# A change to a kernel

A Trainium2 kernel in raw Bass. Each change is traced through the code before it is run; then its result is given, and at the end why.

## The inputs

From the reference program:

~~~python
kernel_name = 'mk_early_fusion_d1_tok_img256_r4_9ddec7'
~~~

The reference program's inputs, by name, type and shape:

~~~text
x: float32 [8, 3, 64, 64]
txt: float32 [8, 77, 64]
L0_tok_ln1_g: float32 [192]
L0_tok_ln1_b: float32 [192]
L0_tok_W1: float32 [192, 64]
L0_tok_b1: float32 [64]
L0_tok_ln2_g: float32 [64]
L0_tok_ln2_b: float32 [64]
L0_tok_Wp1: float32 [64, 64]
L0_tok_bp1: float32 [64]
L0_tok_lnp_g: float32 [64]
L0_tok_lnp_b: float32 [64]
L0_tok_Wp2: float32 [64, 64]
L0_tok_bp2: float32 [64]
L0_attn_x_mix: float32 [6, 64]
L0_attn_W_r: float32 [64, 64]
L0_attn_W_k: float32 [64, 64]
L0_attn_W_v: float32 [64, 64]
L0_attn_W_o: float32 [64, 64]
L0_attn_A_w: float32 [64, 64]
L0_attn_B_w: float32 [64, 64]
L0_attn_b_w: float32 [64]
L0_attn_A_a: float32 [64, 64]
L0_attn_B_a: float32 [64, 64]
L0_attn_b_a: float32 [64]
L0_attn_A_g: float32 [64, 128]
L0_attn_B_g: float32 [128, 64]
L0_attn_k_k: float32 [64]
L0_attn_k_a: float32 [64]
L0_attn_r_k: float32 [64]
L0_attn_gn_w: float32 [64]
L0_attn_gn_b: float32 [64]
L0_ffn_Wg: float32 [64, 8]
L0_ffn_bg: float32 [8]
L0_ffn_bias: float32 [8]
L0_ffn_W1: float32 [8, 64, 128]
L0_ffn_b1: float32 [8, 128]
L0_ffn_W2: float32 [8, 128, 64]
L0_ffn_b2: float32 [8, 64]
~~~

## The kernel

This version passes the check below. Parts that the changes do not touch are left out, as marked.

~~~python
from contextlib import ExitStack
import numpy as np
import concourse.bass as bass
from concourse import mybir
F32 = mybir.dt.float32
F32R = mybir.dt.float32r
ALU = mybir.AluOpType
ACT = mybir.ActivationFunctionType
AX = mybir.AxisListType
P = 128
D = 64
BATCH = 8
G = 2
J = 4
C = 32
# ... lines 16 to 20 left out
NIMG = IMG // C
NTXT = -(-TXT // C)
NCH = 3 * NIMG + NTXT
NU = 1 + NIMG + NTXT
E = 8
EH = 128
T = 3
# ... lines 28 to 40 left out
CONST, NCONST = columns(("ident", P), ("masks", 2 * P), ("suffix", P), ("m1", P),
# ... lines 42 to 50 left out
ARC, NARC = columns(("OV", P), ("H", J * D), ("GW", P), ("GB", P), ("T", J * P), ("Rf", G * P))
BLK = J * D
def constants():
# ... lines 54 to 72 left out
    t[:, CONST["fold"]] = np.tile(np.eye(D), (2, 1))
# ... lines 74 to 79 left out
def build(nc, patches, text, consts, pick, rows, cols, tokw, attw, w1, w2, out):
    ctx = ExitStack()
    with ctx:
# ... lines 83 to 100 left out
        def pairs(ap):
            return ap.rearrange("p (g d) -> p g d", g=2)
        ident = const("ident")
# ... lines 104 to 139 left out
        RR = two("RR", [P, G, D])
# ... lines 141 to 143 left out
        MM = SQ
# ... lines 145 to 148 left out
        LVHA = [two(f"LVHA{i}_", [P, 2, G, D]) for i in range(2)]
        HAT = two("HAT", [P, 3, G, D])
        BP = [two(f"BP{i}_", [P, G, D]) for i in range(2)]
        KP = two("KP", [P, G, D])
        FAB = [two(f"FAB{i}_", [P, 4, P]) for i in range(2)]
# ... lines 154 to 159 left out
        EJ = [two(f"EJ{i}_", [P, J]) for i in range(2)]
        BL = two("BL", [P, G, BLK + P])
        UW = [t[:, :, :].rearrange("p g (w d) -> p g w d", w=2) for t in PI]
        UB = [t[:, :, :, :].rearrange("p g w t -> p g (w t)").rearrange("p g (j d) -> p g j d", j=J) for t in LKT]
# ... lines 164 to 171 stand in the diff
        XHL = [sb(f"XHL{i}", [P, Q, P], F32R) for i in range(GROUPS)]
        CF = sb("CF", [P, GROUPS * Q, E])
        st2 = sb("st2", [P, Q, 6])
# ... lines 175 to 179 left out
        OGT = P0[:, :, :].rearrange("p i c -> p (i c)")[:, Q * D:Q * D + T * P].rearrange("p (c t) -> p c t", c=T)
# ... lines 181 to 201 left out
        PS = ctx.enter_context(nc.psum_tensor("PS", [P, 8, 512], F32))
        def sems(names):
            return [sem(n) for n in names.split()]
        l_patch, l_text, l_ident, l_const, l_pick, l_rows, l_cols, l_tokw, l_attw, l_w1, l_w2 = sems(
# ... lines 206 to 209 left out
        memsets, xtr_ready, xt_dve, xt_act, w_rounded, w_rest, pick_ready, mix_ready, aab_ready, xhd_ready = sems(
# ... lines 211 to 218 left out
        (lvov_ready, lv_ready, uw_ready, uwc_ready, vb_ready, ub_ready, de_ready, fold_ready, hov_ready, hoc_ready,
         t_ready,
         lrb_ready, bpb_ready, bp_ready, rr_ready, k2_ready, gb_ready, blocks, dve1, pool1) = sems(
# ... lines 222 to 226 left out
        s_ready, ops_ready, sps_ready, oo_ready = sems("s_ready ops_ready sps_ready oo_ready")
        (mv2_ready, rs2_ready, og_ready, ogt_ready, ogtc_ready, att_ready, mv3_ready, rs3_ready, xn_ready,
         x1_ready, rank_ready, xr_ready, xd_ready, x2t_ready, xhl_ready, lg_ready, ls_ready, pex_ready,
         cf_ready, cr_ready, cp_ready, ct_ready, ctc_ready) = sems(
# ... lines 231 to 248 left out
        SLOT = [0, 1, 2, 1, 2, 1] + list(range(NU - NTXT, NU))
        HQ = [2 * (k % NIMG) for k in range(3 * NIMG)] + [2 * NIMG + 2 * t for t in range(NTXT)]
        def skip(*_):
# ... lines 252 to 258 stand in the diff
            return PS[:, 6 + s, :] if r else bank(s, 1)
        DONE = {u: 2 * r + s + 1 for r, us in enumerate(SLOTS) for s, u in enumerate(us)}
        LAST = NU - 1
        NX = E * NU
        STEPS = NCH - 1
# ... lines 264 to 509 stand in the diff
            back(4, 3)
            front(5, 2)
            back(5, 0)
            fold(4)
            front(5, 3)
            back(5, 1)
            tail()
            back(5, 2)
            back(5, 3)
            fold(5)
        @block.sync
        def _(sp):
            sp.dma_start(PT[:, :, :], patches).then_inc(l_patch, 16)
            sp.dma_start(KC[:, 0:P], consts[:, 0:P]).then_inc(l_ident, 16)
            sp.dma_start(KC[:, P:], consts[:, P:]).then_inc(l_const, 16)
            sp.dma_start(AW[:, :], attw).then_inc(l_attw, 16)
            sp.dma_start(W1raw, w1).then_inc(l_w1, 16)
# ... lines 527 to 534 left out
        def _(pool):
# ... lines 536 to 545 left out
            def rsqrt0(i, tiles):
                t = slice(tiles.start, tiles.stop)
                pool.wait_ge(var_ready, i + 1)
                c0.link(nc.gpsimd.tensor_scalar(rs0[:, t, :], mv0[:, t, 1:2], EPS, None, ALU.add))
                nc.gpsimd.tensor_tensor(rs0[:, t, :], rs0[:, t, :], half[:, 0:len(tiles)].unsqueeze(2), ALU.pow)\
                    .then_inc(rs_ready, 1)
            def patch():
# ... lines 553 to 565 stand in the diff
                t = ARCH[:, :, ARC["T"]].rearrange("p u (j g d) -> p u j g d", j=J, g=G)
                for u in range(1, LAST):
                    nc.gpsimd.memset(t[0:D, u, :, 1, :], 0.0)
                c0.link(nc.gpsimd.memset(ARCH[0:D, :, w.start + P:w.stop], 0.0))
                for u in range(1, LAST):
# ... lines 571 to 576 stand in the diff
                nc.gpsimd.tensor_tensor(WgH[:, E:2 * E], AW[:, ATTW["Wg"]], WgH[:, 0:E].bitcast(F32), ALU.subtract)\
                    .then_inc(lo_ready, 1)
            def image(i):
                if i % 2 == 0:
                    rsqrt0(2 + i // 2, IMAGE)
# ... lines 582 to 585 left out
            def proj(r, s):
                pool.wait_ge(sgt_ready, 2 * r + (s + 1))
                nc.gpsimd.tensor_scalar(SG[s][:, :], SG[s][:, :], 0.5, 0.5, ALU.mult, ALU.add)\
                    .then_inc(sg_ready, 1)
            def lora(r, s):
# ... lines 591 to 598 left out
            def cum(r, s):
                pool.wait_ge(l_const, 16)
                pool.wait_ge(rk_ready, 2 * r + (s + 1))
                for g in range(G):
                    last = block(VB[s][:, g, :, :], RK[s][:, g, 2:3, :])
                last.then_inc(vb_ready, 1)
            def gates(r, s):
# ... lines 606 to 616 left out
            def fuse(r, s):
# ... lines 618 to 620 left out
                    nc.gpsimd.tensor_tensor(DE[s], const("fold").unsqueeze(1).to_broadcast([P, J, D]),
                                            EJ[r % 2][s][:, :].unsqueeze(2).to_broadcast([P, J, D]), ALU.mult)\
# ... lines 623 to 628 left out
                pool.wait_ge(hoc_ready, 2 * r + (s + 1))
                pool.wait_ge(lv_ready, 2 * r + (s + 1))
                arch = ARCH[:, u, :]
                ov = arch[:, ARC["OV"]]
                if u == 0:
                    nc.gpsimd.tensor_tensor(arch[:, ARC["H"]], arch[:, ARC["H"]], HO[s][:, P:], ALU.add)
                    nc.gpsimd.tensor_tensor(OO[:, 0:G, :].rearrange("p g d -> p (g d)"), ov, HO[s][:, 0:P], ALU.add)\
                        .then_inc(hov_ready, 1)
                elif u == LAST:
                    nc.gpsimd.tensor_tensor(ov, ov, HO[s][:, 0:P], ALU.add).then_inc(hov_ready, 1)
                else:
                    both = arch[:, ARC["OV"].start:ARC["H"].stop]
                    nc.gpsimd.tensor_tensor(both, both, HO[s][:, :], ALU.add).then_inc(hov_ready, 1)
            c2 = Chain(pool, pool2)
            def rsqrt(mv, ve, rs, eps, done):
                c2.link(nc.gpsimd.tensor_scalar(ve[:, :, :], mv[:, :, 1:2], eps, None, ALU.add))
                nc.gpsimd.tensor_tensor(rs[:, :, :], ve[:, :, :], half[:, 0:Q].unsqueeze(2), ALU.pow)\
                    .then_inc(done, 1)
            def stats(i):
                pool.wait_ge(mv2_ready, i + 1)
                rsqrt(mv2, ve2, rs2, GN_EPS, rs2_ready)
# ... lines 650 to 657 stand in the diff
            act.dma_start(HT[:, 4:10, :], text).then_inc(l_text, 16)
            act.dma_start(CL[:, :], cols).then_inc(l_cols, 16)
            act.dma_start(RW[:, :], rows.partition_broadcast(P)).then_inc(l_rows, 16)
            act.dma_start(TW[:, :], tokw).then_inc(l_tokw, 16)
            act.dma_start(pickraw, pick).then_inc(l_pick, 16)
            def texts():
                act.wait_ge(xtr_ready, 1)
                src = PS[:, 0:2, :].rearrange("p b n -> p (b n)").rearrange("p (q j c) -> p q j c", j=J, c=C)
                for u, q in ((3, 0), (4, 2), (5, 4)):
                    copy(XT[D:P, u, :, :, 1:C], src[D:P, q:q + 2, :, 0:C - 1])
                for u, q in ((4, 0), (5, 2)):
                    last = copy(XT[D:P, u, :, :, 0:1], src[D:P, q:q + 2, :, C - 1:C])
                last.then_inc(xt_act, 1)
            def factors():
                act.wait_ge(l_pick, 16)
                act.wait_ge(zeros, 1)
                copy(PK[0:2 * E, 0:E * P], pickraw).then_inc(pick_ready, 1)
# ... lines 675 to 678 left out
                copy(W1h[:, :], W1raw).then_inc(w_rounded, 1)
            def image(i):
# ... lines 681 to 683 left out
                if i == 5:
# ... lines 685 to 691 left out
                    last.then_inc(xt_act, 1)
            def proj(r, s):
# ... lines 694 to 702 left out
            def lora(r, s):
                act.wait_ge(za_ready, 2 * r + (s + 1))
                nc.scalar.activation(TA[s][:, :, :], ZA[s][:, :, :], ACT.Tanh, scale=0.5).then_inc(ta_ready, 1)
                act.wait_ge(wg_ready, 2 * r + (s + 1))
                nc.scalar.activation(TWd[s][:, :, :], wide(r, s)[:, 0:2 * G * D].rearrange(
                    "p (g w d) -> p g w d", g=G, w=2)[:, :, 0, :], ACT.Tanh, scale=0.5).then_inc(tw_ready, 1)
            def cum(r, s):
# ... lines 710 to 717 left out
            def hats(r, s):
                act.wait_ge(ft_ready, 2 * r + (s + 1))
                copy(FAB[r % 2][s][:, :, :].rearrange("p w t -> p (w t)"), bank(s, 0)).then_inc(ftc_ready, 1)
            def turn(r, s):
                act.wait_ge(p1t_ready, 2 * r + (s + 1))
                copy(PI[s][:, :, :].rearrange("p g t -> p (g t)"), bank(s, 0)[:, 0:G * P]).then_inc(p1_ready, 1)
            def tlt(r, li, s):
                if li < 3:
                    act.wait_ge(pp_ready[s], level(r, li, 3))
                    copy(PI[s][:, :, :].rearrange("p g t -> p (g t)"), bank(s, 2)[:, 0:G * P])\
                        .then_inc(pu_ready[s], 1)
                act.wait_ge(qq_ready[s], level(r, li, 4))
                copy(QT[s][:, :, :].rearrange("p g t -> p (g t)"), bank(s, 1)[:, 0:G * P]).then_inc(q_ready[s], 1)
            def apply(r, s):
                act.wait_ge(lvov_ready, 2 * r + (s + 1))
                copy(ARCH[:, SLOTS[r][s], ARC["OV"].start:ARC["H"].stop], bank(s, 1)[:, P:4 * P])
                copy(LVHA[r % 2][s][:, 0, :, :], pairs(bank(s, 1)[:, 0:P])).then_inc(lv_ready, 1)
            def out(r, s):
                act.wait_ge(uw_ready, 2 * r + (s + 1))
                copy(UW[s].rearrange("p g w d -> p (g w d)"), bank(s, 2)[:, 0:2 * P]).then_inc(uwc_ready, 1)
            def fuse(r, s):
                act.wait_ge(fold_ready, 2 * r + (s + 1))
                if r:
                    act.wait_ge(hov_ready, 2 * (r - 1) + (s + 1))
                kept = P if SLOTS[r][s] == LAST else P + BLK
                copy(HO[s][:, 0:kept], bank(s, 2)[:, 0:kept]).then_inc(hoc_ready, 1)
            def heads(i):
                act.wait_ge(ogt_ready, i + 1)
                copy(OGT[:, :, :].rearrange("p c t -> p (c t)"), PS[:, OUT_BANK[i], 0:T * P]).then_inc(ogtc_ready, 1)
            def split(i):
                act.wait_ge(xn_ready, i + 1)
                copy(XD[:, :, 0, :], XN[:, :, :]).then_inc(xr_ready, 1)
            def feat(i, h):
                act.wait_ge(x2t_ready, 2 * i + h + 1)
                copy(XHL[i][:, h * HALF:(h + 1) * HALF, :].rearrange("p q t -> p (q t)"),
                     PS[:, FFN_BANK[i], 0:HALF * P])\
                    .then_inc(xhl_ready, 1)
            def rank(i):
                act.wait_ge(ls_ready, i + 1)
                nc.scalar.activation(PX[:, :, :], LS[:, :, :], ACT.Exp).then_inc(pex_ready, 1)
            def parts(i):
                act.wait_ge(cf_ready, i + 1)
                copy(CP[:, :, 0, :].bitcast(F32R), CF[:, i * Q:(i + 1) * Q, :]).then_inc(cr_ready, 1)
            def weights(i, h):
                act.wait_ge(ct_ready, 2 * i + h + 1)
                copy(CT[i % 2][0:2 * E, h * HALF * P:(h + 1) * HALF * P], PS[0:2 * E, FFN_BANK[i], 0:HALF * P])\
                    .then_inc(ctc_ready, 1)
            def front(u, p):
# ... lines 766 to 772 left out
            def back(u, p):
# ... lines 774 to 778 left out
                copy(YS[:, :], PS[:, Y_BANK, 0:HALF * P]).then_inc(ys_ready, 1)
            run(texts=texts, factors=factors, image=image, proj=proj, lora=lora, cum=cum, hats=hats, turn=turn,
                apply=apply, tlt=tlt, out=out, fuse=fuse, heads=heads, split=split, feat=feat, rank=rank, parts=parts, weights=weights,
                front=front, back=back)
        @block.vector
        def _(dve):
            V = nc.vector
            TT, TS, STT = V.tensor_tensor, V.tensor_scalar, V.scalar_tensor_tensor
# ... lines 787 to 809 left out
            def patch():
# ... lines 811 to 815 left out
            def texts():
# ... lines 817 to 819 left out
                TS(mix[0:D, :], col("mix")[0:D, :], -1.0, 1.0, ALU.mult, ALU.add)
                V.tensor_copy(mix[D:P, :], col("mix")[D:P, :])
                TS(kaH[:, :], RW[:, ROWS["k_a"]], 0.5, None, ALU.mult)
                TT(gbias[:, :], RW[:, ROWS["bg"]], RW[:, ROWS["bias"]], ALU.add)
                c0.link(TS(lnpH[:, :], CL[:, COLS["lnp_g"].start:COLS["lnp_b"].stop], 0.5, None, ALU.mult))
                dve.wait_ge(tr_ready, 1)
                for h in range(2):
# ... lines 827 to 833 stand in the diff
                       ALU.mult)
                TS(Wlora[:, 0:D], AW[:, ATTW["A_w"]], mix[:, 1:2], None, ALU.mult)
                TS(Wlora[:, D:D + P], AW[:, ATTW["A_g"]], mix[:, 5:6], None, ALU.mult)
                dve.wait_ge(xtr_ready, 1)
                src = PS[:, 0:2, :].rearrange("p b n -> p (b n)").rearrange("p (q j c) -> p q j c", j=J, c=C)
                for u, q in ((3, 0), (4, 2), (5, 4)):
                    last = V.tensor_copy(XT[0:D, u, :, :, :], src[0:D, q:q + 2, :, :])
                last.then_inc(xt_dve, 1)
# ... lines 842 to 849 left out
            def image(i):
# ... lines 851 to 859 left out
                if i == 1:
                    TS(nT0[:, :, :], features, col("ln2_g"), col("ln2_b"), ALU.mult, ALU.add).then_inc(nt_ready, 1)
                if i == 3:
                    TS(nT0[:, :, :], features, lnpH[:, 0:1], lnpH[:, 1:2], ALU.mult, ALU.add).then_inc(zh_ready, 1)
                    dve.wait_ge(zh_ready, 1)
                    dve.wait_ge(zt_ready, 1)
                    STT(nT0[:, :, :], th0[:, :, :], 1.0, nT0[:, :, :], ALU.add, ALU.mult).then_inc(nt_ready, 1)
# ... lines 867 to 870 left out
                if i == 5:
# ... lines 872 to 876 left out
                    last.then_inc(xt_dve, 1)
# ... lines 878 to 881 left out
            def proj(r, s):
                dve.wait_ge(rk_ready, 2 * r + (s + 1))
                TT(ZA[s][:, :, :], RK[s][:, :, 3, :], row("b_a"), ALU.add).then_inc(za_ready, 1)
                kk[s] = c1.mark(TT(KK[s][:, :, :], RK[s][:, :, 1, :], row("k_k"), ALU.mult))
                c1.wait(kk[s])
                c1.link(TT(SQ[s][:, :, :], KK[s][:, :, :], KK[s][:, :, :], ALU.mult))
                V.tensor_reduce(SS[s][:, :, :], SQ[s][:, :, :], AX.X, ALU.add).then_inc(ss_ready, 1)
            def lora(r, s):
                dve.wait_ge(tw_ready, 2 * r + (s + 1))
                TS(LW[s][:, :, :], TWd[s][:, :, :], DECAY / 2, DECAY / 2, ALU.mult, ALU.add).then_inc(w_ready, 1)
            def cum(r, s):
# ... lines 893 to 904 left out
                mm = c1.mark(TT(MM[s][:, :, :], RR[s][:, :, :], K2[s][:, :, :], ALU.mult))
                c1.wait(kn[s])
                b2[s] = c1.mark(STT(B2[s][:, :, :], TA[s][:, :, :], 1.0, KN[s][:, :, :], ALU.add, ALU.mult))
                c1.wait(mm)
                bon[s] = c1.mark(V.tensor_reduce(BON[s][:, :, :], MM[s][:, :, :], AX.X, ALU.add))
            def hats(r, s):
# ... lines 911 to 918 left out
                TT(HAT[s][:, 2, :, :], K2[s][:, :, :], NN[s][:, :, :], ALU.mult).then_inc(hat_ready, 1)
                STT(BP[r % 2][s][:, :, :], B2[s][:, :, :], 0.5, EXs[:, 2, :, :], ALU.mult, ALU.mult)\
                    .then_inc(bp_ready, 1)
            def gates(r, s):
# ... lines 923 to 932 left out
                TT(kept[:, :, ARC["GB"]].rearrange("p u (g d) -> p (u g) d", g=G), gate, VBN[s][:, :, :],
                   ALU.mult).then_inc(gb_ready, 1)
            def products(r, s):
                dve.wait_ge(l_const, 16)
                dve.wait_ge(l_ident, 16)
                masks = const("masks")
# ... lines 939 to 943 left out
                TT(QT[s][:, :, :], AT[s][:, :, :], twice(const("m1")), ALU.mult).then_inc(q_ready[s], 1)
            def keep(r, s):
                masks = const("masks")
# ... lines 947 to 953 left out
            def lt(r, li, s):
                dve.wait_ge(y_ready[s], level(r, li, 4))
                TT(YI[s][:, :, :], pairs(bank(s, 2)[:, 0:G * P]), twice(const(f"m{LEVELS[li]}")), ALU.mult)\
                    .then_inc(ysb_ready[s], 1)
            m = Chain(dve, dve2)
            def fuse(r, s):
# ... lines 960 to 964 left out
                for g in range(G):
                    rows_g = slice(g * D, (g + 1) * D)
                    last = TT(ARCH[rows_g, u, ARC["Rf"]][:, g * P:(g + 1) * P], bank(s, 1)[rows_g, BLK:BLK + P],
                              FAB[r % 2][s][rows_g, 1, :], ALU.add)
                if u != LAST:
                    dve.wait_ge(de_ready, len([v for v in DONE if v not in (0, LAST) and DONE[v] <= DONE[u]]))
                    t = ARCH[:, u, ARC["T"]].rearrange("p (j g d) -> p j g d", j=J, g=G)
                    for g in range(G):
                        rows_g = slice(g * D, (g + 1) * D)
                        last = TT(t[rows_g, :, g, :], bank(s, 1)[rows_g, 0:BLK].rearrange("p (j d) -> p j d", j=J),
                                  DE[s][rows_g, :, :], ALU.add)
                last.then_inc(t_ready, 1)
            def state(k):
                return ARCH[:, 0, ARC["H"]] if k == 1 else ST[k % 2][:, :]
            def step(k):
# ... lines 980 to 990 stand in the diff
                    last = V.bn_stats(st[:, q, :], src(q))
                m.link(last)
# ... lines 993 to 995 left out
            def arch(i, q, name):
                return pairs(ARCH[:, SLOT[i * T + q // G], ARC[name]])[:, q % G, :]
            def stats(i):
                dve.wait_ge(hov_ready, DONE[0])
                dve.wait_ge(oo_ready, (i + 1) * T - 1)
                variances_of(lambda q: OO[:, i * Q + q, :], st2, mv2, mv2_ready)
            def centre(i):
                dve.wait_ge(mv2_ready, i + 1)
                for q in range(Q):
                    last = STT(X1[:, q, :], OO[:, i * Q + q, :], mv2[:, q, 0:1], arch(i, q, "GW"),
                               ALU.subtract, ALU.mult)
                last.then_inc(x1_ready, 1)
            def heads(i):
                dve.wait_ge(x1_ready, i + 1)
                dve.wait_ge(rs2_ready, i + 1)
                for q in range(Q):
                    last = STT(OG[:, q, :], X1[:, q, :], rs2[:, q, :], arch(i, q, "GB"), ALU.mult, ALU.add)
                last.then_inc(og_ready, 1)
            def att(i):
                dve.wait_ge(att_ready, i + 1)
                for c in range(T):
                    h = HQ[i * T + c]
                    last = TT(H1[:, i * Q + G * c:i * Q + G * (c + 1), :], HT[:, h:h + G, :],
                              pairs(PS[:, OUT_BANK[i], c * P:(c + 1) * P]), ALU.add)
                m.link(last)
                variances_of(lambda q: H1[:, i * Q + q, :], st3, mv3, mv3_ready)
            def split(i):
                dve.wait_ge(mv3_ready, i + 1)
                m.link(TT(XN[:, :, :], H1[:, i * Q:(i + 1) * Q, :], mv3[:, :, 0:1].to_broadcast([P, Q, D]),
                          ALU.subtract))
                dve.wait_ge(rs3_ready, i + 1)
                TT(XN[:, :, :], XN[:, :, :], rs3[:, :, :].to_broadcast([P, Q, D]), ALU.mult).then_inc(xn_ready, 1)
            def rest(i):
                dve.wait_ge(xn_ready, i + 1)
                dve.wait_ge(xr_ready, i + 1)
                TT(XD[:, :, 1, :], XN[:, :, :], XD[:, :, 0, :].bitcast(F32), ALU.subtract).then_inc(xd_ready, 1)
            def per_tile(ap):
                return ap.to_broadcast([P, Q, E])
            def rank(i):
# ... lines 1035 to 1042 left out
                TT(LS[:, :, :], LG[:, :, :], per_tile(M1[:, :, :]), ALU.subtract).then_inc(ls_ready, 1)
# ... lines 1044 to 1049 left out
                V.tensor_reduce(RKs[:, :, :].unsqueeze(3), D2[:, :, :, :], AX.X, ALU.add).then_inc(rank_ready, 1)
            def choose(i):
                dve.wait_ge(rank_ready, i + 1)
                dve.wait_ge(pex_ready, i + 1)
                m.link(STT(PM[:, :, :], RKs[:, :, :], 2.0, PX[:, :, :], ALU.is_lt, ALU.mult))
                m.link(V.tensor_reduce(SM[:, :, :], PM[:, :, :], AX.X, ALU.add))
                m.link(V.reciprocal(RC[:, :, :], SM[:, :, :]))
                TT(CF[:, i * Q:(i + 1) * Q, :], PM[:, :, :], per_tile(RC[:, :, :]), ALU.mult).then_inc(cf_ready, 1)
            def parts(i):
                dve.wait_ge(cf_ready, i + 1)
                dve.wait_ge(cr_ready, i + 1)
                TT(CP[:, :, 1, :].bitcast(F32R), CF[:, i * Q:(i + 1) * Q, :], CP[:, :, 0, :], ALU.subtract)\
                    .then_inc(cp_ready, 1)
            def gated(x):
# ... lines 1064 to 1067 left out
                TT(HC[x % E], RL[x % len(RL)], PS[:, C_BANK[x % 2], 0:HALF * P], ALU.mult).then_inc(hc_done, 1)
            def front(u, p):
# ... lines 1070 to 1073 left out
            def tail():
                gated(NX - 1)
            def fold(u):
                dve.wait_ge(fin_ready, u + 1)
# ... lines 1078 to 1084 stand in the diff
        @block.tensor
        def _(pe):
            mm = nc.tensor.matmul
            def transpose(dst, src):
                return nc.tensor.transpose(dst, src, ident)
            def patch():
# ... lines 1091 to 1098 left out
            def texts():
# ... lines 1100 to 1106 left out
            def image(i):
# ... lines 1108 to 1115 left out
                if i in (2, 4):
                    pe.wait_ge(nt_ready, i // 2 + 1)
                    for c in range(2):
                        last = mm(PS[:, 6, c * P:(c + 1) * P], nT0[:, c, :], TW[:, TOKW[("Wp1", "Wp2")[i // 2 - 1]]],
# ... lines 1120 to 1130 left out
                        last = doubled(PS[:, 7, q * P:(q + 1) * P], q)
                    last.then_inc(tr_ready, 1)
# ... lines 1133 to 1151 stand in the diff
                x = XT[:, SLOTS[r][s], :, :, :].rearrange("p g j c -> p (g j c)")
                for g in range(G):
                    last = mm(bank(s, 0)[:, g * 4 * D:(g + 1) * 4 * D], tile(x, g), Wproj[:, :],
                              start=True, stop=True)
                last.then_inc(proj_ready, 1)
                mm(wide(r, s)[0:D, 0:G * P], Wlora[:, 0:D], x, start=True, stop=True)
                mm(wide(r, s)[:, G * P:2 * G * P], Wlora[:, D:D + P], x, start=True, stop=True)\
                    .then_inc(hid_ready, 1)
            def lora(r, s):
                pe.wait_ge(th_ready, 2 * r + (s + 1))
                pe.wait_ge(sg_ready, 2 * r + (s + 1))
                for g in range(G):
                    o = wide(r, s)[:, g * 2 * D:(g + 1) * 2 * D]
                    mm(o[:, 0:D], tile(TH[s], g), AW[:, ATTW["B_w"]], start=True, stop=True)
                    last = mm(o[:, D:2 * D], tile(SG[s], g), AW[:, ATTW["B_g"]], start=True, stop=True)
                last.then_inc(wg_ready, 1)
            def cum(r, s):
                pe.wait_ge(l_const, 16)
# ... lines 1170 to 1177 left out
            def hats(r, s):
                pe.wait_ge(hat_ready, 2 * r + (s + 1))
                for w, hat in enumerate((LVHA[r % 2][s][:, 1, :, :], *(HAT[s][:, w, :, :] for w in range(3)))):
                    last = transpose(bank(s, 0)[:, w * P:(w + 1) * P], hat.rearrange("p g d -> p (g d)"))
                last.then_inc(ft_ready, 1)
            def products(r, s):
                pe.wait_ge(ftc_ready, 2 * r + (s + 1))
                if r:
                    pe.wait_ge(q_ready[s], level(r - 1, 4, 5))
                    pe.wait_ge(t_ready, without(0, r - 1, s))
                    pe.wait_ge(hoc_ready, 2 * (r - 1) + (s + 1))
                if r == 0:
                    pe.wait_ge(gb_ready, 2 * r + (s + 1))
# ... lines 1191 to 1197 left out
            def turn(r, s):
                pe.wait_ge(q_ready[s], level(r, 0, 5))
                pe.wait_ge(ftc_ready, 2 * r + (s + 1))
                for g in range(G):
                    last = transpose(bank(s, 0)[:, g * P:(g + 1) * P], QT[s][:, g, :])
                last.then_inc(p1t_ready, 1)
            def apply(r, s):
# ... lines 1205 to 1215 left out
            def lt(r, li, s):
# ... lines 1217 to 1225 left out
            def tlt(r, li, s):
# ... lines 1227 to 1239 left out
            def out(r, s):
                pe.wait_ge(lv_ready, 2 * r + (s + 1))
                pe.wait_ge(q_ready[s], level(r, 4, 5))
                for g in range(G):
                    last = mm(bank(s, 2)[:, g * P:(g + 1) * P], QT[s][:, g, :],
                              LVHA[r % 2][s][:, :, g, :], start=True, stop=True)
                last.then_inc(uw_ready, 1)
            def fuse(r, s):
# ... lines 1248 to 1250 left out
                first = BLK if u == LAST else 0
                if u:
                    for g in range(G):
                        mm(bank(s, 1)[g * D:(g + 1) * D, first:BLK + P], UW[s][:, g, 1, :], BL[s][:, g, first:],
                           start=True, stop=True)
                if u != LAST:
                    pe.wait_ge(ub_ready, without(LAST, r, s))
                    for g in range(G):
                        mm(bank(s, 2)[g * D:(g + 1) * D, P:P + BLK], BP[r % 2][s][:, g, :],
                           UB[s][:, g, :, :].rearrange("p j d -> p (j d)"), start=True, stop=True)
                for g in range(G):
                    last = mm(bank(s, 2)[:, g * D:(g + 1) * D], BL[s][:, g, BLK:], UW[s][:, g, 0, :],
                              start=True, stop=True)
                last.then_inc(fold_ready, 1)
            def state(k):
                return ARCH[:, 0, ARC["H"]] if k == 1 else ST[k % 2][:, :]
            def step(k):
                u = SLOT[k]
# ... lines 1269 to 1302 stand in the diff
                                     OG[:, G * c:G * (c + 1), :].rearrange("p g d -> p (g d)"))
                last.then_inc(ogt_ready, 1)
            def att(i):
                pe.wait_ge(ogtc_ready, i + 1)
                for c in range(T):
                    last = mm(PS[:, OUT_BANK[i], c * P:(c + 1) * P], OGT[:, c, :], AW[:, ATTW["W_o"]],
                              start=True, stop=True)
                last.then_inc(att_ready, 1)
            def feat(i, h):
# ... lines 1312 to 1316 left out
                for t in range(HALF):
                    last = transpose(PS[:, FFN_BANK[i], t * P:(t + 1) * P],
                                     XD[:, h * HALF + t, :, :].rearrange("p w d -> p (w d)").bitcast(F32))
                last.then_inc(x2t_ready, 1)
            def rank(i):
# ... lines 1322 to 1324 left out
                for q in range(Q):
                    last = mm(PS[:, FFN_BANK[i], q * 2 * E:(q + 1) * 2 * E], XHL[i][:, q, :], WgH[:, :],
                              start=True, stop=True)
                last.then_inc(lg_ready, 1)
            def weights(i, h):
                if h:
                    pe.wait_ge(ctc_ready, 2 * i + h)
                else:
                    pe.wait_ge(cp_ready, i + 1)
                for t in range(HALF):
                    last = transpose(PS[0:2 * E, FFN_BANK[i], t * P:(t + 1) * P],
                                     CP[:, h * HALF + t, :, :].rearrange("p w e -> p (w e)"))
                last.then_inc(ct_ready, 1)
            def gates_of(u):
                return CT[u // 2 % 2][:, u % 2 * HALF * P:(u % 2 + 1) * HALF * P]
# ... lines 1340 to 1345 stand in the diff
                    pe.wait_ge(xhl_ready, u + 1)
                if x >= 2:
                    pe.wait_ge(relu_done, x - 1)
                xhl = XHL[u // 2][:, u % 2 * HALF:(u % 2 + 1) * HALF, :].rearrange("p q t -> p (q t)")
                z = PS[:, Z_BANK[x % 2], 0:HALF * P]
                mm(z, W1h[:, e * EH:(e + 1) * EH], xhl, start=True, stop=False)
                mm(z, W1l[:, e * EH:(e + 1) * EH], xhl, start=False, stop=True).then_inc(z_ready, 1)
            def spread(x):
# ... lines 1354 to 1357 left out
                if e == 0:
                    pe.wait_ge(ctc_ready, u + 1)
                if x >= 2:
                    pe.wait_ge(hc_done, x - 1)
                mm(PS[:, C_BANK[x % 2], 0:HALF * P], PK[:, e * P:(e + 1) * P], gates_of(u),
                   start=True, stop=True).then_inc(c_ready, 1)
            def front(u, p):
# ... lines 1365 to 1370 left out
            def tail():
                spread(NX - 1)
            def back(u, p):
# ... lines 1374 to 1379 left out
                for e in (2 * p, 2 * p + 1):
                    pe.wait_ge(hc_done, E * u + e + 1)
                    mm(PS[(e % 2) * D:(e % 2 + 1) * D, Y_BANK, 0:HALF * P], W2[:, e * D:(e + 1) * D],
                       HC[e], start=e < 2, stop=False).then_inc(y_done, 1)
                if p == E // 2 - 1:
                    mm(PS[:, Y_BANK, 0:HALF * P], PK[:, E * P:(E + 1) * P], gates_of(u), start=False, stop=True)\
                        .then_inc(y_sum, 1)
            def fold(u):
# ... lines 1388 to 1390 left out
                for t in range(HALF):
                    last = mm(PS[:, FIN_BANK, t * D:(t + 1) * D], YS[:, t * P:(t + 1) * P], const("fold"),
                              start=True, stop=True)
# ... lines 1394 to 1400 stand in the diff
    from concourse import mybir as _mybir
    from concourse.bass_utils import run_bass_kernel_spmd as _run
    w = {name.replace("L0_", ""): _np.asarray(a) for name, a in inputs.items()}
    def packed(height, layout, width, **parts):
        t = _np.zeros((height, width), _np.float32)
        for name, a in parts.items():
# ... lines 1407 to 1416 left out
    patches = patches.reshape(G, J, NIMG, C, PATCH).transpose(1, 3, 2, 0, 4).reshape(P, NIMG * G, PATCH)
    text = _np.zeros((BATCH, NTXT * C, D), _np.float32)
# ... lines 1419 to 1451 left out
~~~

## The check

Each version is built for the chip and then run in the instruction-level simulator with its race detector on. The run must end, and the outputs must be finite and agree with the reference within bounds. A version can fail by a data race, a semaphore race, a deadlock, NaN or inf, wrong values, a read of memory that it has not written, or a refusal by the build. The simulator fills memory that was never written with NaN and refuses most reads of bytes that still belong to an earlier tile. The race detector takes semaphore waits and drains, with what follows from them, as order. Queue order serves between TensorE's matmuls and transposes, except in the row-tile case below; on another engine it does not order a compute instruction's write after an earlier compute instruction's read, whatever the distance. It also counts as data races, when nothing orders them, two engines on one PSUM bank and 32-partition quadrant, reads included; two matmuls from different row tiles of one tiling mode into one bank and quadrant; and two Pool instructions in which different Q7 cores both read or both write the same 16 partitions, the cores being counted from each operand's start partition. A wait on an engine's compute instruction covers its earlier compute instructions. Most reads of SBUF or PSUM bytes last written under another tensor's name are refused, padding included.

## Change 1, to the kernel above

~~~diff
--- before.py
+++ after.py
@@ -164,8 +164,8 @@
         DE = [t[:, :, :].rearrange("p g t -> p (g t)").rearrange("p (j d) -> p j d", j=J) for t in YI]
         HO = two("HO", [P, BLK + P])
         ARCH = sb("ARCH", [P, NU, NARC])
-        W1raw = ARCH[:, 0, 0:E * EH]
-        pickraw = ARCH[0:2 * E, 1, 0:E * P]
+        W1raw = ARCH[:, 3, 0:E * EH]
+        pickraw = ARCH[0:2 * E, 5, 0:E * P]
         ST = two("ST", [P, J * D])
         OO = sb("OO", [P, NCH * G, D])
         H1 = sb("H1", [P, NCH * G, D])
@@ -252,7 +252,7 @@
             pass
         def level(r, li, levels):
             return r * levels + li + 1
-        SLOTS = ((NU - 2, NU - 1), (0, 1), (2, 3))
+        SLOTS = ((4, 0), (1, 2), (3, 5))
         def bank(s, i):
             return PS[:, 3 * s + i, :]
         def wide(r, s):
@@ -264,246 +264,237 @@
         def without(u, r, s):
             return 2 * r + s + 1 - (2 * r + s + 1 >= DONE[u])
         IMAGE, TEXT = range(4), range(4, 10)
-        SCAN_BANK, Z_BANK, C_BANK, Y_BANK, FIN_BANK = (6, 7), (3, 4), (5, 0), 1, 2
-        OUT_BANK = (2, 1, 7)
-        FFN_BANK = (2, 6, 7)
-        WARM_BANK = 5
-        def run(patch=skip, texts=skip, factors=skip, image=skip, proj=skip, lora=skip, cum=skip, hats=skip,
+        SCAN_BANK, Z_BANK, C_BANK, Y_BANK, FIN_BANK = 6, (3, 4), (5, 0), 1, 2
+        TO, READ = slice(0, BLK), slice(BLK, BLK + P)
+        OUT_BANK = (7, 6, 7)
+        FFN_BANK = (7, 6, 7)
+        def run(patch=skip, texts=skip, mixes=skip, clear=skip, factors=skip, blank=skip, remain=skip, image=skip, proj=skip, lora=skip, cum=skip, hats=skip,
                 gates=skip, products=skip, keep=skip, turn=skip, apply=skip, lt=skip, tlt=skip, out=skip, fuse=skip,
                 step=skip, read=skip, stats=skip, centre=skip, heads=skip, att=skip, split=skip, rest=skip,
-                feat=skip, rank=skip, choose=skip, parts=skip, weights=skip, front=skip, back=skip, fold=skip, tail=skip, warm=skip):
+                feat=skip, rank=skip, choose=skip, parts=skip, weights=skip, front=skip, back=skip, fold=skip, tail=skip):
             patch()
             texts()
+            clear()
+            mixes()
+            image(0)
+            proj(0, 0)
+            lora(0, 0)
             factors()
-            proj(0, 0)
-            proj(0, 1)
-            image(0)
-            lora(0, 0)
-            warm(6)
+            cum(0, 0)
             image(1)
-            cum(0, 0)
-            warm(1)
             image(2)
-            lora(0, 1)
-            warm(2)
+            blank()
             hats(0, 0)
-            warm(3)
             gates(0, 0)
             image(3)
+            image(4)
             products(0, 0)
-            warm(1)
+            image(5)
+            keep(0, 0)
+            turn(0, 0)
+            proj(0, 1)
+            apply(0, 0)
+            lt(0, 0, 0)
+            lora(0, 1)
+            tlt(0, 0, 0)
+            lt(0, 1, 0)
             cum(0, 1)
-            warm(4)
+            tlt(0, 1, 0)
             hats(0, 1)
             gates(0, 1)
-            keep(0, 0)
-            image(4)
-            turn(0, 0)
+            lt(0, 2, 0)
+            proj(1, 0)
             products(0, 1)
+            tlt(0, 2, 0)
             keep(0, 1)
-            apply(0, 0)
-            lt(0, 0, 0)
+            lora(1, 0)
+            lt(0, 3, 0)
             turn(0, 1)
             apply(0, 1)
-            image(5)
-            tlt(0, 0, 0)
             lt(0, 0, 1)
-            proj(1, 0)
-            lt(0, 1, 0)
-            proj(1, 1)
+            tlt(0, 3, 0)
+            cum(1, 0)
             tlt(0, 0, 1)
-            tlt(0, 1, 0)
+            out(0, 0)
+            hats(1, 0)
             lt(0, 1, 1)
-            lt(0, 2, 0)
-            lora(1, 0)
+            fuse(0, 0)
             tlt(0, 1, 1)
-            lora(1, 1)
-            tlt(0, 2, 0)
             lt(0, 2, 1)
-            cum(1, 0)
-            cum(1, 1)
-            tlt(0, 2, 1)
-            lt(0, 3, 0)
-            lt(0, 3, 1)
-            tlt(0, 3, 1)
-            tlt(0, 3, 0)
-            hats(1, 0)
-            out(0, 0)
-            out(0, 1)
-            hats(1, 1)
-            fuse(0, 0)
-            fuse(0, 1)
             products(1, 0)
             keep(1, 0)
+            gates(1, 0)
+            tlt(0, 2, 1)
+            proj(1, 1)
+            lt(0, 3, 1)
+            turn(1, 0)
+            apply(1, 0)
+            tlt(0, 3, 1)
+            lt(1, 0, 0)
+            lora(1, 1)
+            tlt(1, 0, 0)
+            out(0, 1)
+            cum(1, 1)
+            lt(1, 1, 0)
+            fuse(0, 1)
+            hats(1, 1)
+            gates(1, 1)
+            tlt(1, 1, 0)
             products(1, 1)
-            turn(1, 0)
-            gates(1, 0)
-            lt(1, 0, 0)
+            lt(1, 2, 0)
+            proj(2, 0)
+            tlt(1, 2, 0)
+            turn(1, 1)
             keep(1, 1)
-            gates(1, 1)
-            apply(1, 0)
-            proj(2, 0)
-            tlt(1, 0, 0)
-            turn(1, 1)
+            lt(1, 3, 0)
+            lora(2, 0)
+            tlt(1, 3, 0)
+            lt(1, 0, 1)
+            out(1, 0)
+            cum(2, 0)
             apply(1, 1)
-            lt(1, 0, 1)
-            lt(1, 1, 0)
-            lora(2, 0)
+            fuse(1, 0)
             tlt(1, 0, 1)
+            lt(1, 1, 1)
+            tlt(1, 1, 1)
+            hats(2, 0)
+            lt(1, 2, 1)
+            gates(2, 0)
             proj(2, 1)
-            lt(1, 1, 1)
-            tlt(1, 1, 0)
-            tlt(1, 1, 1)
-            lt(1, 2, 0)
-            cum(2, 0)
-            lt(1, 2, 1)
-            tlt(1, 2, 0)
+            products(2, 0)
+            step(1)
+            keep(2, 0)
+            tlt(1, 2, 1)
+            turn(2, 0)
+            lt(1, 3, 1)
             lora(2, 1)
-            lt(1, 3, 0)
-            tlt(1, 2, 1)
-            tlt(1, 3, 0)
-            out(1, 0)
+            tlt(1, 3, 1)
+            lt(2, 0, 0)
             cum(2, 1)
-            hats(2, 0)
-            lt(1, 3, 1)
-            fuse(1, 0)
-            tlt(1, 3, 1)
+            out(1, 1)
+            apply(2, 0)
+            fuse(1, 1)
+            tlt(2, 0, 0)
+            read(1)
+            lt(2, 1, 0)
+            tlt(2, 1, 0)
             hats(2, 1)
-            products(2, 0)
-            out(1, 1)
-            keep(2, 0)
-            turn(2, 0)
-            fuse(1, 1)
-            lt(2, 0, 0)
-            gates(2, 0)
+            step(2)
+            lt(2, 2, 0)
+            gates(2, 1)
             products(2, 1)
+            read(2)
+            tlt(2, 2, 0)
+            turn(2, 1)
             keep(2, 1)
-            gates(2, 1)
-            apply(2, 0)
-            turn(2, 1)
-            tlt(2, 0, 0)
-            apply(2, 1)
-            lt(2, 0, 1)
-            lt(2, 1, 0)
-            tlt(2, 0, 1)
-            tlt(2, 1, 0)
-            lt(2, 1, 1)
-            lt(2, 2, 0)
-            tlt(2, 1, 1)
-            tlt(2, 2, 0)
-            lt(2, 2, 1)
             lt(2, 3, 0)
-            tlt(2, 2, 1)
-            tlt(2, 3, 0)
-            out(2, 0)
-            step(1)
-            read(1)
-            fuse(2, 0)
-            lt(2, 3, 1)
-            step(2)
-            read(2)
-            tlt(2, 3, 1)
             stats(0)
             step(3)
+            lt(2, 0, 1)
+            apply(2, 1)
+            tlt(2, 3, 0)
             centre(0)
             read(3)
+            out(2, 0)
+            tlt(2, 0, 1)
+            heads(0)
             step(4)
+            fuse(2, 0)
+            read(4)
+            lt(2, 1, 1)
+            att(0)
+            step(5)
+            remain()
+            tlt(2, 1, 1)
+            lt(2, 2, 1)
+            tlt(2, 2, 1)
+            split(0)
+            read(5)
+            rest(0)
+            feat(0, 0)
+            stats(1)
+            lt(2, 3, 1)
+            centre(1)
+            feat(0, 1)
+            tlt(2, 3, 1)
             out(2, 1)
-            read(4)
-            step(5)
-            fuse(2, 1)
-            read(5)
-            warm(5, 2 * len(SLOTS))
-            heads(0)
-            stats(1)
-            warm(1)
-            att(0)
-            step(6)
-            read(6)
-            warm(1)
-            split(0)
-            rest(0)
-            centre(1)
-            read(7)
-            step(7)
-            warm(2)
-            feat(0, 0)
-            feat(0, 1)
-            warm(1)
             heads(1)
             rank(0)
-            warm(1)
             att(1)
-            warm(10)
             choose(0)
             parts(0)
+            split(1)
+            rest(1)
             weights(0, 0)
-            split(1)
-            read(8)
-            rest(1)
-            stats(2)
+            fuse(2, 1)
+            feat(1, 0)
+            feat(1, 1)
             front(0, 0)
             front(0, 1)
-            feat(1, 0)
-            weights(0, 1)
-            centre(2)
+            rank(1)
             front(0, 2)
             back(0, 0)
             front(0, 3)
             back(0, 1)
-            feat(1, 1)
-            heads(2)
-            rank(1)
+            weights(0, 1)
+            choose(1)
+            parts(1)
+            weights(1, 0)
+            weights(1, 1)
             front(1, 0)
             back(0, 2)
             front(1, 1)
             back(0, 3)
-            att(2)
+            step(6)
+            read(6)
             front(1, 2)
             back(1, 0)
             fold(0)
             front(1, 3)
             back(1, 1)
-            split(2)
-            choose(1)
-            parts(1)
-            rest(2)
-            weights(1, 0)
-            feat(2, 0)
-            weights(1, 1)
+            step(7)
+            read(7)
+            read(8)
+            stats(2)
+            centre(2)
             front(2, 0)
             back(1, 2)
             front(2, 1)
             back(1, 3)
-            feat(2, 1)
+            heads(2)
+            att(2)
             front(2, 2)
             back(2, 0)
             fold(1)
             front(2, 3)
             back(2, 1)
-            rank(2)
-            choose(2)
+            split(2)
+            rest(2)
+            feat(2, 0)
             front(3, 0)
             back(2, 2)
             front(3, 1)
             back(2, 3)
-            parts(2)
+            feat(2, 1)
             front(3, 2)
             back(3, 0)
             fold(2)
             front(3, 3)
             back(3, 1)
+            rank(2)
+            choose(2)
+            parts(2)
             weights(2, 0)
             front(4, 0)
             back(3, 2)
             front(4, 1)
             back(3, 3)
+            weights(2, 1)
             front(4, 2)
             back(4, 0)
             fold(3)
             front(4, 3)
             back(4, 1)
-            weights(2, 1)
             front(5, 0)
             back(4, 2)
             front(5, 1)
@@ -553,13 +544,15 @@
                 rsqrt0(0, IMAGE)
             def texts():
                 rsqrt0(1, TEXT)
-            def factors():
+            def clear():
                 nc.gpsimd.memset(PK[:, :].bitcast(F32), 0.0)
                 for s in range(2):
                     last = nc.gpsimd.memset(CT[s][:, :].bitcast(F32), 0.0)
                 last.then_inc(zeros, 1)
+            def factors():
                 pool.wait_ge(w_rounded, 1)
                 nc.gpsimd.tensor_tensor(W1l[:, :], W1raw, W1h[:, :].bitcast(F32), ALU.subtract).then_inc(w_rest, 1)
+            def blank():
                 pool.wait_ge(w_rest, 1)
                 pool.wait_ge(pick_ready, 1)
                 w = ARC["Rf"]
@@ -571,6 +564,7 @@
                     nc.gpsimd.memset(t[D:P, u, :, 0, :], 0.0)
                 nc.gpsimd.memset(ARCH[D:P, :, w.start:w.start + P], 0.0).then_inc(blocks, 1)
                 pool.wait_ge(blocks, 1)
+            def remain():
                 pool.wait_ge(hi_ready, 1)
                 nc.gpsimd.tensor_tensor(PK[0:2 * E, E * P + D:(E + 1) * P], AW[0:2 * E, ATTW["b2"]][:, 0:D],
                                         PK[0:2 * E, E * P:E * P + D].bitcast(F32), ALU.subtract)
@@ -650,8 +644,8 @@
             def att(i):
                 pool.wait_ge(mv3_ready, i + 1)
                 rsqrt(mv3, ve3, rs3, EPS, rs3_ready)
-            run(patch=patch, texts=texts, factors=factors, image=image, proj=proj, lora=lora, cum=cum, gates=gates,
-                fuse=fuse, stats=stats, att=att)
+            run(patch=patch, texts=texts, clear=clear, factors=factors, blank=blank, remain=remain, image=image, proj=proj,
+                lora=lora, cum=cum, gates=gates, fuse=fuse, stats=stats, att=att)
         @block.scalar
         def _(act):
             copy = nc.scalar.copy
@@ -827,7 +821,7 @@
                     last = TS(xT0[0:PH, h, :], PS[0:PH, 6 + h, :], col("ln1_g")[0:PH, h:h + 1],
                               col("ln1_b")[0:PH, h:h + 1], ALU.mult, ALU.add)
                 last.then_inc(nt_ready, 1)
-            def factors():
+            def mixes():
                 dve.wait_ge(l_attw, 16)
                 for i, m in ((0, 0), (1, 2), (2, 3)):
                     TS(Wproj[:, i * D:(i + 1) * D], AW[:, ATTW["rkv"]][:, i * D:(i + 1) * D], mix[:, m:m + 1], None,
@@ -980,11 +974,11 @@
                 u = SLOT[k]
                 dve.wait_ge(hov_ready, DONE[u])
                 dve.wait_ge(sps_ready, k)
-                TT(state(k + 1), ARCH[:, u, ARC["H"]], PS[:, SCAN_BANK[0], 0:BLK], ALU.add).then_inc(s_ready, 1)
+                TT(state(k + 1), ARCH[:, u, ARC["H"]], PS[:, SCAN_BANK, TO], ALU.add).then_inc(s_ready, 1)
             def read(k):
                 dve.wait_ge(hov_ready, DONE[SLOT[k]])
                 dve.wait_ge(ops_ready, k)
-                TT(OO[:, G * k:G * (k + 1), :], pairs(PS[:, SCAN_BANK[1], 0:P]),
+                TT(OO[:, G * k:G * (k + 1), :], pairs(PS[:, SCAN_BANK, READ]),
                    pairs(ARCH[:, SLOT[k], ARC["OV"]]), ALU.add).then_inc(oo_ready, 1)
             def variances_of(src, st, mv, done):
                 for q in range(Q):
@@ -1078,7 +1072,7 @@
                 h = H1[:, u * HALF:(u + 1) * HALF, :]
                 TT(h, h, PS[:, FIN_BANK, 0:HALF * D].rearrange("p (q d) -> p q d", q=HALF), ALU.add)\
                     .then_inc(fin_done, 1)
-            run(patch=patch, texts=texts, factors=factors, image=image, proj=proj, lora=lora, cum=cum, hats=hats,
+            run(patch=patch, texts=texts, mixes=mixes, image=image, proj=proj, lora=lora, cum=cum, hats=hats,
                 gates=gates, products=products, keep=keep, lt=lt, fuse=fuse, step=step, read=read,
                 stats=stats, centre=centre, heads=heads, att=att, split=split, rest=rest, rank=rank, choose=choose,
                 parts=parts, front=front, fold=fold, tail=tail)
@@ -1133,19 +1127,12 @@
             masks = const("masks")
             def tile(t, g):
                 return t[:, g * P:(g + 1) * P]
-            def warm(n, free=0):
-                pe.wait_ge(l_const, 16)
-                if free:
-                    pe.wait_ge(hoc_ready, free)
-                for _ in range(n):
-                    mm(PS[:, WARM_BANK, 0:2 * P], ident, masks, start=True, stop=True)
             def proj(r, s):
                 if r == 0:
                     pe.wait_ge(mix_ready, 1)
                     pe.wait_ge(memsets, 1)
-                if r < 2:
-                    pe.wait_ge(xt_dve, r + 1)
-                    pe.wait_ge(xt_act, r + 1)
+                    pe.wait_ge(xt_dve, s + 1)
+                    pe.wait_ge(xt_act, s + 1)
                 if r:
                     pe.wait_ge(p1_ready, 2 * (r - 1) + (s + 1))
                     pe.wait_ge(gb_ready, 2 * (r - 1) + (s + 1))
@@ -1269,34 +1256,35 @@
                 pe.wait_ge(t_ready, DONE[u] - (DONE[u] >= DONE[0]))
                 if k == 1:
                     pe.wait_ge(hov_ready, DONE[0])
-                    pe.wait_ge(gb_ready, NU)
+                    pe.wait_ge(gb_ready, NU - 1)
                 else:
                     pe.wait_ge(s_ready, k - 1)
+                    pe.wait_ge(oo_ready, k - 1)
+                if k == 2 * T:
+                    pe.wait_ge(ctc_ready, 4)
                 t = ARCH[:, u, ARC["T"]]
                 for j in range(J):
-                    last = mm(PS[:, SCAN_BANK[0], j * D:(j + 1) * D], t[:, j * P:(j + 1) * P],
+                    last = mm(PS[:, SCAN_BANK, j * D:(j + 1) * D], t[:, j * P:(j + 1) * P],
                               state(k)[:, j * D:(j + 1) * D], start=True, stop=True)
                 last.then_inc(sps_ready, 1)
             def read(k):
                 u = SLOT[k]
                 pe.wait_ge(t_ready, DONE[u] - (DONE[u] >= DONE[0]))
-                if k == 1:
-                    pe.wait_ge(hov_ready, DONE[0])
-                    pe.wait_ge(gb_ready, NU)
-                else:
+                pe.wait_ge(s_ready, min(k, STEPS - 1))
+                if k == STEPS:
                     pe.wait_ge(oo_ready, k - 1)
-                    pe.wait_ge(s_ready, k - 1)
                 rf = ARCH[:, SLOT[k], ARC["Rf"]]
                 for g in range(G):
                     for j in range(J):
-                        last = mm(PS[j * C:(j + 1) * C, SCAN_BANK[1], g * D:(g + 1) * D],
+                        last = mm(PS[j * C:(j + 1) * C, SCAN_BANK, BLK + g * D:BLK + (g + 1) * D],
                                   rf[:, g * P + j * C:g * P + (j + 1) * C], state(k)[:, j * D:(j + 1) * D],
                                   start=True, stop=True)
                 last.then_inc(ops_ready, 1)
             def heads(i):
                 if i == 0:
-                    pe.wait_ge(hoc_ready, NU)
-                    pe.wait_ge(t_ready, NU - 1)
+                    pe.wait_ge(gb_ready, NU)
+                if i == 2:
+                    pe.wait_ge(ctc_ready, 2)
                 pe.wait_ge(og_ready, i + 1)
                 for c in range(T):
                     last = transpose(PS[:, OUT_BANK[i], c * P:(c + 1) * P],
@@ -1340,6 +1328,8 @@
             def hidden(x):
                 u, e = divmod(x, E)
                 if x == 0:
+                    pe.wait_ge(hoc_ready, NU)
+                    pe.wait_ge(t_ready, NU - 1)
                     pe.wait_ge(w_rounded, 1)
                     pe.wait_ge(w_rest, 1)
                 if e == 0:
@@ -1394,7 +1384,7 @@
                 last.then_inc(fin_ready, 1)
             run(patch=patch, texts=texts, image=image, proj=proj, lora=lora, cum=cum, hats=hats, products=products,
                 turn=turn, apply=apply, lt=lt, tlt=tlt, out=out, fuse=fuse, step=step, read=read, heads=heads, att=att,
-                feat=feat, rank=rank, weights=weights, front=front, back=back, fold=fold, tail=tail, warm=warm)
+                feat=feat, rank=rank, weights=weights, front=front, back=back, fold=fold, tail=tail)
 def kernel(**inputs):
     import numpy as _np
     import concourse.bacc as _bacc
~~~

### Trace

1. The diff in order.
 - W1raw moves from ARCH slot 0 to slot 3, pickraw from slot 1 to slot 5.
 - SLOTS becomes ((4,0),(1,2),(3,5)).
 - SCAN_BANK becomes the single bank 6, with TO 0:256 and READ 256:384. OUT_BANK and FFN_BANK become (7,6,7). WARM_BANK goes.
 - `run` is reordered, with new stages mixes, clear, blank, remain.
 - Pool factors is split into clear, factors, blank, remain; DVE factors is renamed mixes.
 - DVE step and read take the new columns.
 - PE loses warm, and proj's xt waits become `s + 1` under `r == 0`.
 - PE step, read, heads and hidden get changed waits.

2. Constants. SLOT = [0,1,2,1,2,1] plus three text slots, so NIMG=2, NTXT=3, NCH=9, NU=6, LAST=5, STEPS=8. With T=3, Q=6 and HALF=3. DONE becomes 4:1, 0:2, 1:3, 2:4, 3:5, 5:6.

3. Raw weights in ARCH. W1raw is columns 0:1024 of slot 3: OV, H, GW, GB and part of T. Does blank's memset of T in slot 3 hit a live read? ACT's read carries `w_rounded`, which pool factors waits for. Pool's own read carries `w_rest`, and blank opens with `pool.wait_ge(w_rest, 1)`. pickraw (slot 5) is guarded by `pick_ready`; blank's T loop stops at slot 4, and Rf starts at 1152, outside it. Slot 3 and slot 5 are next written in round 2. ACT apply(2,1) follows ACT fuse(1,0), which waits hov_ready 1 from Pool fuse(0,0), behind blank. That orders the write after pickraw's read.

4. XT readiness. proj(0,0) takes unit 4 and waits 1: its shifted column 0 comes from `(4, 0)` in texts, before the first xt_act. proj(0,1) takes unit 0 and waits 2, given by image(5), which precedes it in `run`. Units 1, 2, 3 and 5 have no wait of their own, but PE has already passed 2. Unit 3's missing column 0 belongs to the image group, also covered.

5. Counts around unit 0, now at r=0, s=1. products(1,0) waits t_ready without(0,0,0)=1; products(1,1) also 2-1=1, and fuse(0,0) gives it. products(2,0) waits 2 (fuse(1,0)), products(2,1) waits 3 (fuse(1,1)). All are earlier in the run. de_ready for u=1 counts units 4 and 1, i.e. 2, for u=3 it is 4. ub_ready excludes only LAST, at position 6. These agree.

6. wide banks. proj(1,0) writes bank 6, used before by images; both xt counts reached 2. proj(2,0) waits gb_ready 3 (gates(1,0)) and p1_ready 3 (turn(1,0)), both already run. proj(2,1) waits 4 and 4: gates(1,1) and turn(1,1) precede it. products(0,s) waits gb_ready s+1 for wide(0,s) in bank(s,1), and both gates come first. PE apply(r-1,s) precedes each proj(r,s).

7. The scan's first trip. step(1) writes bank 6, last held by wide(2,0). It waits gb_ready 5, which is gates(2,0), already called. hov_ready 2 is fuse(0,1). t_ready for slot 1 is 3-1=2. wide(2,1) is in bank 7, so the lower gb count leaves nothing in bank 6.

8. Can PE write bank 6 while DVE reads it, now both halves share a bank? step(k) for k≥2 waits s_ready k-1 and oo_ready k-1, so both DVE reads of trip k-1 are done. read(k) waits s_ready k, so DVE's read of TO for k is done. Middle trip 4: step waits 3 and 3, read waits s_ready 4. Last: step(7) waits 6 and 6; read(7) waits min(7,7)=7; read(8) waits s_ready 7 and oo_ready 7. PSUM collisions count per bank and quadrant, reads included, as the Trainium skill's PSUM page says; each pair here is ordered. Matmuls use start=True with no accumulation pending in bank 6.

9. State buffer. DVE step(k) writes ST[(k+1)%2], also read by PE read(k-1). That read is earlier on PE than step(k), whose sps_ready k is awaited; the tensor engine page states matmuls complete in program order. Closed.

10. Bank 6 changing hands. heads(1) writes after og_ready 2; DVE's step(5) and read(5) come before that increment. att(1) waits ogtc_ready 2. rank(1) and weights(1,0), (1,1) follow, the latter ending with ctc_ready 4. step(6) has `k == 2 * T` and waits ctc_ready 4, and both weights(1) calls precede it.

11. Bank 7. heads(0) waits gb_ready 6, and gates(2,1) precedes it. feat(0), rank(0), weights(0,0), weights(0,1) stay there. heads(2) waits ctc_ready 2, the end of weights(0,1). Later uses of bank 7 belong to group 2.

12. Banks 0 to 5 for the FFN. hidden(0) now waits hoc_ready 6 and t_ready 5, and fuse(2,1) precedes front(0,0). LAST contributes to t_ready through Rf, unit 0 apparently does not, giving 5. The removed heads waits are thus replaced here.

13. Removed warm: it also waited l_const on PE. image(1) now follows cum(0,0), which has `pe.wait_ge(l_const, 16)`; image(0) and lora(0,0) stood before the first warm already.

14. Deadlock: every engine follows one `run` order, so only a wait on a later stage can hang. stats(0) needs oo_ready 2 (read(2) done), stats(1) 5, stats(2) 8 with read(8) just before. front(1) needs ctc_ready 2, front(4) needs 5, front(5) needs 6; weights come before each. feat(1,0), (1,1) precede front(2). remain precedes rank(0) and needs hi_ready from ACT factors, much earlier.

15. Single buffers. X1: centre(1) follows att(0), whose att_ready depends on og_ready. mv2: heads(0) waited rs2_ready before stats(1). XD: ACT feat(0,1) waits x2t_ready 2 before split(1). CP: ACT weights(0,1) waits ct_ready 2 before parts(1). CT[0]: weights(2,0) waits ct_ready 5, issued after PE's uses of units 0 and 1. BL: fuse(r-1,s) precedes each products(r,s) and keep(r,s). Storage in lines 175 to 201 is left out, so an alias of tail and round buffers cannot be examined.

16. Weighing: no fault follows from printed lines. The riskiest new access is PE's write of READ in bank 6 beside DVE's read of TO, closed by `pe.wait_ge(s_ready, min(k, STEPS - 1))`. The remaining doubt is the omitted waits and aliases under the new overlap. A pass is forecast.

Verdict before the run: it passes the check (chance of passing: 77 in 100).

### Result

The version passed the check.

## Why change 1 passed

A near version failed with a data race:

~~~text
PsumBankConflict: PSUM bank conflict (core 0): PE WRITE(PS) and the earlier DVE READ(PS) both use PSUM bank 4, partitions 0-31, and nothing orders them: the earlier instruction is DVE instruction #401 and engine PE is only synchronized with DVE instructions through #400.
Prior Instruction I-1473 : DVE TensorTensor wait:S[fold_ready]>=6 out=[dt.float32@ARCH_set+8192:[[8448, 64], [1, 128]]] in=[dt.float32@PS_set+2304:[[4096, 64], [1, 128]], dt.float32@FAB0_1_set+128:[[512, 64], [1, 128]]] op=AluOpType.add 
[cut]
~~~

From that version to this one:

~~~diff
--- before.py
+++ after.py
@@ -1329,4 +1329,6 @@
                 u, e = divmod(x, E)
                 if x == 0:
+                    pe.wait_ge(hoc_ready, NU)
+                    pe.wait_ge(t_ready, NU - 1)
                     pe.wait_ge(w_rounded, 1)
                     pe.wait_ge(w_rest, 1)
~~~

The weak place is the hand-over of banks 3 to 5 from the rounds to the FFN. The change drops `pe.wait_ge(hoc_ready, NU)` and `pe.wait_ge(t_ready, NU - 1)` from PE `heads(0)`, which now comes before `fuse(2, 1)`, and puts them in `hidden` at `x == 0`.

The near version lacks those two lines. Its message names a DVE read at `PS_set+2304`, which is 4·512+256: bank 4, column 256, the `BLK:BLK + P` part of `bank(1, 1)`. The output `ARCH_set+8192` is 5·1408+1152, `Rf` of unit 5, so this is the g=0 add of DVE `fuse(2, 1)`. The PE writer is likely `hidden(1)`, since `Z_BANK[1]` is 4 and x=1 has no `relu_done` wait. DVE's `rest(1)` stands before `fuse(2, 1)`, so `feat(1, 0)` and `feat(1, 1)` bring no cover; PE was synchronized only through #400.

`t_ready` reaches 5 only at the last add of `fuse(2, 1)` if unit 0 gives none, as `without(0, …)` implies. That wait closes the pair. `hoc_ready` 6 covers ACT's copy out of bank 5, which `C_BANK[0]` reuses; its absence alone was not run.

The deciding rule is in the message and the Trainium skill's PSUM page: two engines on one bank and quadrant need an order, reads included.

On a chip. No chip run of this version is shown, and a pass in the simulator leaves that open.

The trace in hindsight. The forecast was right. Step 12 decided it: `hoc_ready` 6 and `t_ready` 5 at `hidden(0)`, with `fuse(2,1)` ahead of `front(0,0)`, replace the waits removed from `heads`. It did not name the bank 4 reader and writer, and step 16 gave the greatest risk to bank 6 instead. Step 12's "unit 0 apparently does not" rests on left-out lines, as do step 14's "hi_ready from ACT factors" and step 4's account of unit 3's column 0. The pass settles, for the simulator, step 15's doubt about aliases in the left-out storage lines.

To carry over. When stages are reordered and a wait is moved because its old place now comes before the work it waited for, find the first new user of each handed-over PSUM bank and check that a wait there, or earlier on its engine, covers the last reader on each other engine.
